# A change to a kernel

A Trainium2 kernel in raw Bass. Each change is traced through the code before it is run; then its result is given, and at the end why.

## The inputs

From the reference program:

~~~python
kernel_name = 'mk_sandwich_d1_jaxref_r4_cb061b'
_drawn_inputs = setup_inputs
def setup_inputs(seed: int=0):
    np.random.seed(seed)
    _w = jnp.asarray
    def _L0_attn_setup():
        import jax, jax.numpy as jnp
        import numpy as np
        import math
        DIM = 256
        HEADS = 16
        HEAD_DIM = DIM // HEADS
        B, N = (1, 1024)
        key = jax.random.key(seed)
        k1, k2, k3, k4 = jax.random.split(key, 4)
        content = jax.random.normal(k1, (B, N, DIM), dtype=jnp.float32)
        Wq = jnp.eye(DIM, dtype=jnp.float32) + 0.02 * jax.random.normal(k2, (DIM, DIM), dtype=jnp.float32)
        Wk = jnp.eye(DIM, dtype=jnp.float32) + 0.02 * jax.random.normal(k3, (DIM, DIM), dtype=jnp.float32)
        Wv = jnp.eye(DIM, dtype=jnp.float32) + 0.02 * jax.random.normal(k4, (DIM, DIM), dtype=jnp.float32)
        return {'content': content, 'Wq': Wq, 'Wk': Wk, 'Wv': Wv}
    _L0_attn_in = _L0_attn_setup()
    def _L0_ffn_setup():
        import jax, jax.numpy as jnp
        import numpy as np
        B, S, D = (4, 512, 256)
        E, K = (8, 2)
        DFF = 4 * D
        key = jax.random.key(seed)
        k1, k2, k3, k4 = jax.random.split(key, 4)
        x = jax.random.normal(k1, (B, S, D), dtype=jnp.float32)
        router_w = jax.random.normal(k2, (D, E), dtype=jnp.float32) * (1.0 / np.sqrt(D))
        w_fc = jax.random.normal(k3, (E, D, DFF), dtype=jnp.float32) * (1.0 / np.sqrt(D))
        w_proj = jax.random.normal(k4, (E, DFF, D), dtype=jnp.float32) * (1.0 / np.sqrt(DFF))
        return {'x': x, 'router_w': router_w, 'w_fc': w_fc, 'w_proj': w_proj}
    _L0_ffn_in = _L0_ffn_setup()
    _d = {'L0_attn_content': _L0_attn_in['content'], 'L0_attn_Wq': _L0_attn_in['Wq'], 'L0_attn_Wk': _L0_attn_in['Wk'], 'L0_attn_Wv': _L0_attn_in['Wv'], 'L0_ffn_router_w': _L0_ffn_in['router_w'], 'L0_ffn_w_fc': _L0_ffn_in['w_fc'], 'L0_ffn_w_proj': _L0_ffn_in['w_proj']}
    _x0 = _d['L0_attn_content']
    _d['L0_attn_content'] = jax.random.normal(jax.random.fold_in(jax.random.key(seed), 1), (4, 1024, 256), dtype=_x0.dtype)
    del _x0
    return _d
def setup_inputs(seed=0):
    import zlib
    import numpy as np
    out = dict(_drawn_inputs(seed))
    spreads = {}
    factors = {}
    for name, (base, spread) in spreads.items():
        noise = np.random.default_rng([zlib.crc32(name.encode()), seed]).standard_normal(out[name].shape)
        drawn = base * np.exp(spread * noise) if base else spread * noise
        out[name] = jnp.asarray(drawn.astype(out[name].dtype))
    for name, factor in factors.items():
        out[name] = (out[name] * factor).astype(out[name].dtype)
    return out
~~~

## The kernel

This version passes the check below. Parts that the changes do not touch are left out, as marked.

~~~python
import concourse.bass as bass
from concourse import mybir
from contextlib import ExitStack
def sandwich(nc, x_d, wq_d, wk_d, wv_d, router_d, wfc_d, wproj_d, out_d):
    F32, BF16, I32, U32 = mybir.dt.float32, mybir.dt.bfloat16, mybir.dt.int32, mybir.dt.uint32
    ACT = mybir.ActivationFunctionType
    ALU = mybir.AluOpType
    AX = mybir.AxisListType
    ds = bass.ds
    P = 128
    NB, N, D = x_d.shape
    H, DH = 16, D // 16
    KC = D // P
    QT = N // P
    NH = NB * H
    TT = NB * QT
    E, _, FF = wfc_d.shape
    FC = FF // P
    TOPK = 2
    NT = TT * TOPK + E - 1
    REG = NB * N + P
    CT = 512
    TPC = CT // P
    CPB = N // CT
    TERMS = 6
    SROWS = TERMS * DH
    Q_SCALE = DH ** -0.5
    EPS = 1e-5
    WSTEP = KC * FF
    assert WSTEP == FC * D and CPB == 2 and N == 1024
    qk_d = nc.dram_tensor("qk_parts", [2, 3, NB * D, N], BF16, kind="Internal").ap()
# ... lines 32 to 36 left out
    with ctx:
        def sb(name, shape, dt=F32):
            return ctx.enter_context(nc.sbuf_tensor(name, shape, dt))
        def sem(name):
            return ctx.enter_context(nc.semaphore(name))
        wfc = sb("wfc", [P, E * WSTEP])
        arena = sb("arena", [P, E * WSTEP])
# ... lines 44 to 62 stand in the diff
            pa, pb = yx_f, x1_f
        else:
            pa = sb("pa", [P, 32 * KB])[:, :]
            pb = sb("pb", [P, 16 * KB])[:, :]
# ... lines 67 to 73 left out
        o = 12 * KB
        resid = [pb[:, o + s * CT:o + (s + 1) * CT] for s in range(2)]
        ident = sb("ident", [P, P])
        stats = sb("stats", [P, 2, TPC, 6])
        mv = sb("mv", [P, 2, TPC, 2])
# ... lines 79 to 86 stand in the diff
        mres = sb("mres", [P, 2, QT])
        zero8 = sb("zero8", [P, QT])
# ... lines 89 to 93 left out
        causal = sb("causal", [P, P])
# ... lines 95 to 97 left out
        po_sb = rt[:, 0:N]
# ... lines 99 to 127 left out
        first, valid, rowf = [rt[0:1, i * NT:(i + 1) * NT] for i in range(3)]
# ... lines 129 to 152 left out
        def bk(i):
            return ps[:, i, :]
        s_w = sem("s_w")
        s_ident = sem("s_ident")
        s_const = sem("s_const")
# ... lines 158 to 169 left out
        s_p3 = sem("s_p3")
        s_st = [sem(f"s_st{g}") for g in range(4)]
# ... lines 172 to 182 stand in the diff
        s_ex = sem("s_ex")
        s_vc = sem("s_vc")
        s_ST = sem("s_ST")
        s_expB = sem("s_expB")
        s_mask = sem("s_mask")
        s_pv = sem("s_pv")
# ... lines 189 to 196 stand in the diff
        s_pad = sem("s_pad")
        s_xin = sem("s_xin")
# ... lines 199 to 237 left out
        s_std3 = sem("s_std3")
        s_o = sem("s_o")
# ... lines 240 to 303 stand in the diff
            if NB > 2:
                with eng.Fori(1, NB - 1) as b:
                    for cc in range(CPB):
                        step(b, cc, True)
            if NB > 1:
                for cc in range(CPB):
                    step(NB - 1, cc, cc + 1 < CPB)
        @block.sync
        def _(sp):
            for s in range(CPB):
                sp.dma_start(xc[s], x_t[:, s * TPC:(s + 1) * TPC, :]).then_inc(s_x[s], 16)
            for w, src in enumerate((wq_d, wk_d, wv_d)):
                sp.dma_start(wqkv[:, w], src.rearrange("(k p) d -> p k d", p=P)).then_inc(s_w, 16)
            sp.dma_start(router[:, :, :], router_d.rearrange("(k p) e -> p k e", p=P)).then_inc(s_w, 16)
            def store_parts(b, cc):
                c = CPB * b + cc
                for g in range(4):
                    sp.wait_ge(s_p3, 4 * c + g + 1)
                    ty, cg = divmod(g, KC)
                    sp.dma_start(qk_d[ty, :, ds(b * D + cg * P, P), cc * CT:(cc + 1) * CT]
                                 .rearrange("s r t -> r s t"), parts[g]).then_inc(s_st[g], 16)
            def load_next(b, cc):
                sp.wait_ge(s_xt, KC * (CPB * b + cc + 1))
                sp.dma_start(xc[cc], x_t[:, ds((CPB * (b + 1) + cc) * TPC, TPC), :]).then_inc(s_x[cc], 16)
            if NB > 1:
                with sp.Fori(0, NB - 1) as b:
                    for cc in range(CPB):
# ... lines 331 to 371 stand in the diff
            sp.wait_ge(s_pad, 1)
            sp.wait_ge(s_zero, 2)
            with sp.Fori(0, E) as e:
                at = sp.value_load(pad[0:1, ds(e, 1)], min_val=0, max_val=E * REG - P)
                sp.dma_start(xs_d[ds(at, P), :], zero).then_inc(s_xsz, 16)
            def fetch(t, s):
                at = sp.value_load(row[0:1, ds(t, 1)], min_val=0, max_val=E * REG - P)
                sp.dma_start(xslot[s], xs_d[ds(at, P), :]).then_inc(s_xs[s], 16)
            sp.wait_ge(s_tab, 1)
            sp.wait_ge(s_xsz, 16 * E)
            sp.wait_ge(s_sc, 16 * TT * TOPK)
            for s in range(2):
                fetch(s, s)
            def store_tile(t, s):
                sp.wait_ge(s_yo, t + 1)
                sp.dma_start(ys_d[ds(t * P, P), :], yslot[s]).then_inc(s_ys[s], 16)
# ... lines 388 to 400 left out
            with sp.Fori(0, TT // NG) as g:
                for j in range(NG):
                    sp.wait_ge(s_o, NG * g + j + 1)
                    sp.dma_start(out_t[:, ds(NG * g + j, 1), :], ct[j][:, 1:2, :]).then_inc(s_out[j], 16)
            for j in range(NG):
                sp.wait_ge(s_out[j], 16 * TT // NG)
        @block.gpsimd
        def _(pool):
            pool.memset(ident[:, :], 0.0).then_inc(s_const, 1)
            pool.memset(lower[:, :], 1.0).then_inc(s_const, 1)
            pool.memset(tle[:, :, :], 1.0).then_inc(s_const, 1)
            pool.memset(ones[:, :], 1.0).then_inc(s_const, 1)
            pool.memset(causal[:, :], 1.0).then_inc(s_const, 1)
# ... lines 414 to 423 stand in the diff
            pool.iota(region[:, :], [[REG, E]], base=0, channel_multiplier=0,
                      allow_small_or_imprecise_dtypes=True).then_inc(s_const, 1)
            pool.iota(thr[:, :], [[P, TT]], base=0, channel_multiplier=0,
# ... lines 427 to 433 stand in the diff
                               base=0, pattern=[[1, P]], channel_multiplier=-1).then_inc(s_const, 1)
            pool.affine_select(out=causal[:, :], in_=causal[:, :], compare_op=ALU.is_ge, fill=0.0, base=0,
                               pattern=[[1, P]], channel_multiplier=-1).then_inc(s_const, 1)
            pool.affine_select(out=identb[:, :], in_=identb[:, :], compare_op=ALU.not_equal, fill=1.0,
# ... lines 438 to 444 stand in the diff
            pool.affine_select(out=tle[:, :, :], in_=tle[:, :, :], compare_op=ALU.is_ge, fill=0.0,
                               base=0, pattern=[[1, E], [-1, E]], channel_multiplier=0).then_inc(s_const, 1)
            def split(b, cc):
                for g in range(4):
                    n = 4 * (CPB * b + cc) + g
                    pool.wait_ge(s_p2, n + 1)
                    pool.tensor_tensor(parts[g][:, 2, :], resid[g % 2], parts[g][:, 1, :],
                                       ALU.subtract).then_inc(s_p3, 1)
# ... lines 453 to 464 stand in the diff
                        pool.tensor_tensor(parts_[:, 0, :], nm, zero8[:, :], ALU.add).then_inc(s_sp, 1)
                        pool.wait_ge(s_sp, 4 * h + 1)
                        pool.tensor_tensor(mres[:, s, :], nm, parts_[:, 0, :], ALU.subtract).then_inc(s_sp, 1)
                        pool.wait_ge(s_sp, 4 * h + 2)
                        pool.tensor_tensor(parts_[:, 1, :], mres[:, s, :], zero8[:, :], ALU.add).then_inc(s_sp, 1)
# ... lines 470 to 495 stand in the diff
            pool.memset(zero, 0.0).then_inc(s_zero, 1)
            def add_x1(g):
                pool.wait_ge(s_y2, g + 1)
                pool.tensor_tensor(x1[:, g * TPC:(g + 1) * TPC, :], x1[:, g * TPC:(g + 1) * TPC, :],
                                   yx[:, g * TPC:(g + 1) * TPC, :], ALU.add).then_inc(s_add, 1)
# ... lines 501 to 526 left out
        def _(act):
# ... lines 528 to 536 left out
            def project(b, cc, nxt):
                c = CPB * b + cc
                for g in range(4):
# ... lines 540 to 542 left out
                    wait_pos(act, s_st[g], 16 * c)
                    nc.scalar.mul(parts[g][:, 0, :], bk(2 + g), Q_SCALE if g < KC else 1.0).then_inc(s_p1, 1)
                if nxt:
                    copy_xn(c + 1, 1 - cc)
                for j in range(2):
                    act.wait_ge(s_v, 2 * c + j + 1)
                    for t in range(2):
                        i = TPC * cc + 2 * j + t
                        dst = v_sb.rearrange("p (b h i d) -> p b h i d", b=NB, h=H, i=QT)[:, ds(b, 1), :, i, :]
                        ins = nc.scalar.copy(dst, bk(6 + j)[:, t * D:(t + 1) * D]
                                             .rearrange("p (b h d) -> p b h d", b=1, h=H))
                    ins.then_inc(s_ve, 1)
            root_c(0, 0)
            copy_xn(0, 0)
# ... lines 557 to 588 stand in the diff
            def root_y(g):
                act.wait_ge(s_vary, g + 1)
# ... lines 591 to 594 left out
            def copy_x2(g):
                for kc in range(KC):
                    act.wait_ge(s_x2t, KC * g + kc + 1)
                    nc.scalar.copy(x2T[:, kc, :], bk(kc)).then_inc(s_x2e, 1)
# ... lines 599 to 633 left out
        def _(pe):
# ... lines 635 to 644 left out
            def project(b, cc, nxt):
# ... lines 646 to 648 left out
                for g in range(4):
                    wait_pos(pe, s_res, 4 * c + g - 3)
                    ty, cg = divmod(g, KC)
# ... lines 652 to 657 left out
                for j in range(2):
                    wait_pos(pe, s_ve, 2 * c + j - 1)
                    for t in range(2):
                        for kc in range(KC):
                            ins = nc.tensor.matmul(bk(6 + j)[:, t * D:(t + 1) * D],
                                                   xnT[cc][:, kc, (2 * j + t) * P:(2 * j + t + 1) * P],
                                                   wqkv[:, 2, kc, :], start=(kc == 0), stop=(kc == KC - 1))
                    ins.then_inc(s_v, 1)
            turn(0, 0)
# ... lines 667 to 736 stand in the diff
                pe.wait_ge(s_x2, g + 1)
                for kc in range(KC):
                    wait_pos(pe, s_x2e, KC * g + kc - 1)
                    for t in range(TPC):
                        ins = nc.tensor.transpose(bk(kc)[:, t * P:(t + 1) * P],
                                                  yx[:, g * TPC + t, kc * P:(kc + 1) * P], ident[:, :])
                    ins.then_inc(s_x2t, 1)
                pe.wait_ge(s_x2e, KC * (g + 1))
# ... lines 745 to 751 left out
            def count(g):
# ... lines 753 to 756 left out
                for t in range(g * TPC, (g + 1) * TPC):
                    ins = nc.tensor.matmul(rank[:, t + 1:TT + 1, :], ones[:, :],
                                           oh_bf[:, t, :].unsqueeze(1).to_broadcast([P, TT - t, E]),
                                           start=False, stop=(t == TT - 1), skip_group_check=True)
# ... lines 761 to 763 left out
            for g in range(1, G):
                count(g - 1)
# ... lines 766 to 772 stand in the diff
                for kc in range(KC):
                    ins = nc.tensor.transpose(bk(0)[:, kc * P:(kc + 1) * P], xslot[s][:, kc * P:(kc + 1) * P],
                                              ident[:, :])
                ins.then_inc(s_mt, 1)
            def first_product(t, off):
                pe.wait_ge(s_me, t + 1)
                for hf in range(2):
                    wait_pos(pe, s_ge, 2 * t + hf - 1)
# ... lines 781 to 826 left out
        def _(dve):
# ... lines 828 to 855 left out
            def project(b, cc, nxt):
                c = CPB * b + cc
                for g in range(4):
# ... lines 859 to 864 left out
                    nc.vector.scalar_tensor_tensor(out=resid[g % 2], in0=bk(2 + g),
                                                   scalar=Q_SCALE if g < KC else 1.0, in1=parts[g][:, 0, :],
                                                   op0=ALU.mult, op1=ALU.subtract).then_inc(s_res, 1)
                    dve.wait_ge(s_res, 4 * c + g + 1)
                    wait_pos(dve, s_st[g], 16 * c)
                    nc.vector.tensor_copy(parts[g][:, 1, :], resid[g % 2]).then_inc(s_p2, 1)
                if nxt:
                    copy_xn(c + 1, 1 - cc)
            stats_c(0, 0, 16)
            apply_c(0, 0)
            copy_xn(0, 0)
# ... lines 876 to 924 stand in the diff
            G = TT // TPC
            def rows(buf, g):
                return [buf[:, ds(g * TPC + t, 1), :] for t in range(TPC)]
            def stats_y(g):
                ln_stats(rows(yx, g), 0, TPC, s_bny, CH * g, s_vary)
            def apply_y(g):
                dve.wait_ge(s_stdy, g + 1)
                ln_apply(rows(yx, g), rows(yx, g), 0, TPC, s_bny, CH * (g + 1)).then_inc(s_y2, 1)
# ... lines 933 to 935 left out
            def apply_x(g):
                dve.wait_ge(s_stdx, g + 1)
                ln_apply(rows(yx, g), rows(x1, g), 1, TPC, s_bnx, CH * (g + 1)).then_inc(s_x2, 1)
# ... lines 939 to 980 left out
            def group(g, third, fourth):
# ... lines 982 to 984 left out
                apply_x(g - 1)
                if third:
# ... lines 987 to 993 stand in the diff
                group(g, g >= 2, False)
            if G > 3:
                with dve.Fori(3, G) as g:
# ... lines 997 to 1124 left out
def kernel(**inputs):
# ... lines 1126 to 1131 left out
    for name in _INS:
        a = _np.ascontiguousarray(inputs[name])
        arrays[f"in_{name}"] = a
        args.append(nc.dram_tensor(f"in_{name}", a.shape, _mybir.dt.from_np(a.dtype), kind="ExternalInput").ap())
    shape = inputs[_INS[0]].shape
    args.append(nc.dram_tensor("out_0", shape, _mybir.dt.float32, kind="ExternalOutput").ap())
# ... lines 1138 to 1140 left out
~~~

## The check

Each version is built for the chip and then run in the instruction-level simulator with its race detector on. The run must end, and the outputs must be finite and agree with the reference within bounds. A version can fail by a data race, a semaphore race, a deadlock, NaN or inf, wrong values, a read of memory that it has not written, or a refusal by the build. The simulator fills memory that was never written with NaN and refuses most reads of bytes that still belong to an earlier tile. The race detector takes semaphore waits and drains, with what follows from them, as order. Queue order serves between TensorE's matmuls and transposes, except in the row-tile case below; on another engine it does not order a compute instruction's write after an earlier compute instruction's read, whatever the distance. It also counts as data races, when nothing orders them, two engines on one PSUM bank and 32-partition quadrant, reads included; two matmuls from different row tiles of one tiling mode into one bank and quadrant; and two Pool instructions in which different Q7 cores both read or both write the same 16 partitions, the cores being counted from each operand's start partition. A wait on an engine's compute instruction covers its earlier compute instructions. Most reads of SBUF or PSUM bytes last written under another tensor's name are refused, padding included.

## Change 1, to the kernel above

~~~diff
--- before.py
+++ after.py
@@ -44,19 +44,24 @@
         yx = sb("yx", [P, TT, D])
         x1 = sb("x1", [P, TT, D])
         KB = 256
+        GH = 4
+        NSL = 3
+        VW = DH + 1
+        GQK = GH * 2 * KB
         v_sb = arena[:, 0:NH * QT * DH]
         a0 = NH * QT * DH
-        qs = [arena[:, a0 + s * 2 * KB:a0 + (s + 1) * 2 * KB].bitcast(BF16) for s in range(4)]
-        a0 += 8 * KB
-        ks = [arena[:, a0 + s * 2 * KB:a0 + (s + 1) * 2 * KB].bitcast(BF16) for s in range(4)]
-        a0 += 8 * KB
-        NET = 6
-        et_sb = [arena[:, a0 + s * 512:a0 + (s + 1) * 512] for s in range(NET)]
-        a0 += NET * 512
-        VW = DH + 1
-        vh = [arena[:, a0 + s * QT * VW:a0 + (s + 1) * QT * VW].rearrange("p (i d) -> p i d", d=VW) for s in range(2)]
-        a0 += 2 * QT * VW
-        assert a0 <= E * WSTEP
+        slots = [arena[:, a0:a0 + 2 * GQK], arena[:, a0 + 2 * GQK:a0 + 4 * GQK], wfc[:, 6 * WSTEP:8 * WSTEP]]
+        assert a0 + 4 * GQK <= E * WSTEP and 2 * GQK == 2 * WSTEP
+        qs = [sl[:, 0:GQK].bitcast(BF16).rearrange("p (h n) -> p h n", h=GH) for sl in slots]
+        ks = [sl[:, GQK:2 * GQK].bitcast(BF16).rearrange("p (h n) -> p h n", h=GH) for sl in slots]
+        NET = 3
+        w0 = 2 * WSTEP
+        et_sb = [wfc[:, w0 + s * GH * 512:w0 + (s + 1) * GH * 512].rearrange("p (h q) -> p h q", h=GH)
+                 for s in range(NET)]
+        w0 += NET * GH * 512
+        vh = [wfc[:, w0 + s * GH * QT * VW:w0 + (s + 1) * GH * QT * VW].rearrange("p (h i d) -> p h i d", h=GH, d=VW)
+              for s in range(NSL)]
+        assert w0 + NSL * GH * QT * VW <= 6 * WSTEP
         yx_f = yx[:, :, :].rearrange("p t d -> p (t d)")
         x1_f = x1[:, :, :].rearrange("p t d -> p (t d)")
         if NB == 4:
@@ -79,8 +84,7 @@
         std = sb("std", [P, 2, TPC])
         rstd = sb("rstd", [P, 2, TPC])
         negmax = sb("negmax", [P, 2, QT])
-        den = sb("den", [P, 4, QT])
-        den_u = sb("den_u", [P, 4, QT])
+        den = sb("den", [P, NSL, GH, QT])
         den_t = sb("den_t", [P, QT, 4])
         rden = sb("rden", [P, QT, 4])
         mparts = sb("mparts", [P, 2, 3, QT], BF16)
@@ -172,11 +176,10 @@
         s_v = sem("s_v")
         s_ve = sem("s_ve")
         s_wfc = sem("s_wfc")
-        s_ld = [sem(f"s_ld{i}") for i in range(4)]
+        s_ld = [sem(f"s_ld{i}") for i in range(NSL)]
         s_S = sem("s_S")
         s_max = sem("s_max")
         s_exp = sem("s_exp")
-        s_denc = sem("s_denc")
         s_sp = sem("s_sp")
         s_mtp = sem("s_mtp")
         s_mtc = sem("s_mtc")
@@ -189,8 +192,8 @@
         s_poz = sem("s_poz")
         s_poc = sem("s_poc")
         s_T4 = sem("s_T4")
-        s_oc = sem("s_oc")
-        s_nc = sem("s_nc")
+        s_dt = sem("s_dt")
+        s_rc = sem("s_rc")
         s_norm = sem("s_norm")
         s_zero = sem("s_zero")
         s_xsz = sem("s_xsz")
@@ -240,64 +243,81 @@
         s_out = [sem(f"s_out{i}") for i in range(NG)]
         s_warm = sem("s_warm")
         block = ctx.enter_context(nc.Block())
-        U = 4 * QT
-        NGR = NH // 4
-        LAG_M, LAG_E, LAG_B, LAG_P = 9, 10, 12, 14
-        STEP_C, STEP_T, STEP_N, TAIL = (10, 13), (12, 16), (12, 16), 19
-        STEP_D = 2 * QT + 2
+        U = GH * QT
+        NGR = NH // GH
         MROW = 96
         MR = 3 * QT
-        assert SROWS == MROW and N == 1024
-        chunks = []
-        for i in range(QT):
-            for q0, q1 in ((i * P, 512), (max(i * P, 512), N)):
-                if q0 < q1:
-                    chunks.append((i, q0, q1 - q0, len(chunks)))
-        NC = len(chunks)
-        of_tile = {i: [ch for ch in chunks if ch[0] == i] for i in range(QT)}
-        assert NC % NET == 0
+        assert SROWS == MROW and N == 1024 and NGR == 16 and QT == 8
+        S_ORDER = (0, 7, 6, 1, 2, 5, 4, 3)
+        BURSTS = ((0, 0), (0, 1), (7, 1), (1, 0), (1, 1), (6, 1), (2, 0), (2, 1), (5, 1), (3, 0), (3, 1), (4, 1))
+        NBU = len(BURSTS)
+        NCH = NBU * GH
+        LAG_M, LAG_E, LAG_B, LAG_P = 9, 10, 4, 2
+        def extent(b):
+            i, hf = BURSTS[b]
+            q0 = max(i * P, hf * 512)
+            return q0, (hf + 1) * 512 - q0
+        def diagonal(b):
+            i, hf = BURSTS[b]
+            return hf == i // 4
+        NDG = sum(diagonal(b) for b in range(NBU))
+        weight = [130 + extent(b)[1] for b in range(NBU) for _ in range(GH)]
+        at_chunk = [U + LAG_B + U * sum(weight[:c]) // sum(weight) for c in range(NCH)]
+        at_mask = [at_chunk[GH * b + GH - 1] for b in range(NBU)]
+        at_burst = [x + LAG_P for x in at_mask]
+        ends = [max(b for b in range(NBU) if BURSTS[b][1] == hf) for hf in range(2)]
+        at_poc = [at_burst[b] + 1 for b in ends]
+        at_turn = [x + 2 for x in at_poc]
+        at_m = [QT * hl + LAG_M for hl in range(GH)]
+        at_parts = [QT * hl + QT for hl in range(GH)]
+        at_ex = [QT * hl + LAG_E for hl in range(GH)]
+        AT_VH = U - 2
+        def due(at, k):
+            return [(n, x // U) for n, x in enumerate(at) if x % U == k]
         events = []
         for k in range(U):
-            if k in STEP_T:
-                events.append(("t", k, -4, STEP_T.index(k)))
-            if (k - LAG_M) % QT == 0:
-                events.append(("m", k, (k - LAG_M) // QT, 0))
-            for ch in of_tile[(k - LAG_B) % QT]:
-                events.append(("s", k, (k - LAG_B) // QT, ch[3]))
+            events += [("t", b, back) for b, back in due(at_turn, k)]
+            events += [("m", hl, back) for hl, back in due(at_m, k)]
+            events += [("s", c, back) for c, back in due(at_chunk, k)]
         assert len(events) % 2 == 0
-        at_event = {ev: n for n, ev in enumerate(events)}
-        def ebank(kind, k, hl, c):
-            return 4 + at_event[(kind, k, hl, c)] % 2
-        def free_bank(pe, p, first, tail, ev):
-            n = at_event[ev] - 2
+        at_event = {ev[:2]: n for n, ev in enumerate(events)}
+        def ebank(kind, n):
+            return 4 + at_event[(kind, n)] % 2
+        def live(p, back):
+            return not isinstance(p, int) or 0 <= p - back < NGR
+        def free_bank(pe, p, kind, n):
+            m, pp = at_event[(kind, n)] - 2, p
             while True:
-                back, m = (1, n + len(events)) if n < 0 else (0, n)
-                kind, _, hl, c = events[m]
-                if first and back:
-                    return
-                if not back and not live(hl, first, tail):
-                    n -= 2
+                if m < 0:
+                    m, pp = m + len(events), pp - 1
+                    if isinstance(pp, int) and pp < 0:
+                        return
+                what, c, back = events[m]
+                if not live(pp, back):
+                    m -= 2
                     continue
-                h = 4 * p + hl - 4 * back
-                if kind == "m":
-                    pe.wait_ge(s_mtc, h + 1)
-                elif kind == "s":
-                    pe.wait_ge(s_expB, NC * h + c + 1)
+                g = pp - back
+                if what == "m":
+                    pe.wait_ge(s_mtc, GH * g + c + 1)
+                elif what == "s":
+                    pe.wait_ge(s_expB, NCH * g + c + 1)
                 else:
-                    pe.wait_ge(s_oc, 2 * (p - back - 1) + c + 1)
+                    pe.wait_ge(s_norm, 2 * g + c + 1)
                 return
         CRT, CRP = 5, 3
-        def live(u, first, tail):
-            return not (first and u < 0) and not (tail and u >= 0)
+        NCONST = 24
         def wait_pos(eng, s, v):
             if isinstance(v, int) and v <= 0:
                 return
             eng.wait_ge(s, v)
         def groups(eng, body):
-            body(0, range(U), True, False)
-            with eng.Fori(1, NGR) as p:
-                body(p, range(U), False, False)
-            body(NGR, range(TAIL), False, True)
+            for p in range(NSL):
+                body(p, p)
+            with eng.Fori(0, (NGR - 1 - NSL) // NSL) as r:
+                for u in range(NSL):
+                    body(NSL * r + (NSL + u), u)
+            for p in range(NGR - 1, NGR + 2):
+                body(p, p % NSL)
         def chunk_steps(eng, step):
             for cc in range(CPB):
                 step(0, cc, NB > 1 or cc + 1 < CPB)
@@ -331,41 +351,40 @@
                         load_next(b, cc)
                         store_parts(b, cc)
             Q_TERMS, K_TERMS = (0, 1, 2, 0, 1, 0), (0, 0, 0, 1, 1, 2)
-            def load_head(h, s):
-                for ty, (dst, terms) in enumerate(((qs[s], Q_TERMS), (ks[s], K_TERMS))):
+            def load_group(g, u):
+                for ty, (dst, terms) in enumerate(((qs[u], Q_TERMS), (ks[u], K_TERMS))):
                     for r, part in enumerate(terms):
-                        sp.dma_start(dst[r * DH:(r + 1) * DH, :], qk_d[ty, part, ds(h * DH, DH), :])\
-                          .then_inc(s_ld[s], 16)
-            def first_heads():
-                sp.wait_ge(s_const, 18)
-                for g in range(4):
-                    sp.wait_ge(s_st[g], 16 * CPB)
-                for hl in range(4):
-                    load_head(hl, hl)
+                        sp.dma_start(dst[r * DH:(r + 1) * DH, :, :],
+                                     qk_d[ty, part, ds(g * (GH * DH), GH * DH), :].rearrange("(h d) n -> d h n", d=DH))\
+                          .then_inc(s_ld[u], 16)
             for cc in range(CPB):
                 store_parts(NB - 1, cc)
-                if cc == (CPB - 1 if NB == 1 else 0):
-                    first_heads()
+                if cc == 0:
+                    sp.wait_ge(s_const, NCONST - 6)
+                    for g in range(4):
+                        sp.wait_ge(s_st[g], 16 * CPB)
+                    load_group(0, 0)
+            for u in range(1, NSL):
+                load_group(u, u)
             for g in range(4):
                 sp.wait_ge(s_st[g], 16 * NB * CPB)
             sp.wait_ge(s_ve, 2 * NB * CPB)
             sp.dma_start(x1[:, :, :], x_t).then_inc(s_xin, 16)
             wfc_v = wfc_d.rearrange("e (k p) f -> p (e k) f", p=P)
             wfc_s = wfc[:, :].rearrange("p (c f) -> p c f", f=FF)
-            PIECES = 2 * E * KC
-            HF = FF // 2
-            def load_wfc(j):
-                at = (slice(None), ds(j // 2, 1), ds((j % 2) * HF, HF))
-                sp.dma_start(wfc_s[at], wfc_v[at]).then_inc(s_wfc, 16)
-            for j in [0, 1] + list(range(2 * NGR, PIECES)):
-                load_wfc(j)
-            with sp.Fori(1, NGR) as p:
-                for hl in range(4):
-                    sp.wait_ge(s_ST, NC * (4 * p + hl - 3))
-                    load_head(4 * p + hl, hl)
-                    if hl % 2:
-                        load_wfc(2 * p + hl // 2)
-            sp.wait_ge(s_pv, NH * QT)
+            def load_wfc(c):
+                sp.dma_start(wfc_s[:, c:c + 1, :], wfc_v[:, c:c + 1, :]).then_inc(s_wfc, 16)
+            for c in range(2 * KC):
+                load_wfc(c)
+            with sp.Fori(0, (NGR - 1 - NSL) // NSL) as r:
+                for u in range(NSL):
+                    sp.wait_ge(s_ST, NCH * (NSL * r + (u + 1)))
+                    load_group(NSL * r + (NSL + u), u)
+            sp.wait_ge(s_ST, NCH * (NGR - NSL))
+            load_group(NGR - 1, (NGR - 1) % NSL)
+            sp.wait_ge(s_pv, NBU * NGR)
+            for c in range(2 * KC, E * KC):
+                load_wfc(c)
             for e in range(E):
                 sp.dma_start(arena[:, e * WSTEP:(e + 1) * WSTEP].rearrange("p (c d) -> p c d", c=FC),
                              wproj_d[e].rearrange("(c p) d -> p c d", p=P)).then_inc(s_wp, 16)
@@ -414,10 +433,12 @@
             pool.memset(identb[:, :], 0.0).then_inc(s_const, 1)
             pool.memset(dmask[:, :], 0.0).then_inc(s_const, 1)
             pool.memset(zero8[:, :], 0.0).then_inc(s_const, 1)
-            for s in range(2):
-                pool.memset(vh[s], 1.0).then_inc(s_const, 1)
-            for s in range(4):
-                pool.memset(ks[s], 1.0).then_inc(s_const, 1)
+            for u in range(NSL):
+                pool.memset(vh[u], 1.0).then_inc(s_const, 1)
+            pool.wait_ge(s_const, 8 + NSL)
+            for u in range(NSL):
+                pool.memset(ks[u][MROW:MROW + MR], 1.0).then_inc(s_const, 1)
+            pool.wait_ge(s_const, 8 + 2 * NSL)
             pool.memset(cst0[:, :], 0.0).then_inc(s_zero, 1)
             pool.iota(iota_e[:, :], [[1, E]], base=0, channel_multiplier=0,
                       allow_small_or_imprecise_dtypes=True).then_inc(s_const, 1)
@@ -427,7 +448,7 @@
                       allow_small_or_imprecise_dtypes=True).then_inc(s_const, 1)
             pool.iota(iota_t[:, :], [[1, NT]], base=0, channel_multiplier=0,
                       allow_small_or_imprecise_dtypes=True).then_inc(s_const, 1)
-            pool.wait_ge(s_const, 18)
+            pool.wait_ge(s_const, NCONST - 6)
             pool.affine_select(out=ident[:, :], in_=ident[:, :], compare_op=ALU.not_equal, fill=1.0,
                                base=0, pattern=[[-1, P]], channel_multiplier=1).then_inc(s_ident, 1)
             pool.affine_select(out=lower[:, :], in_=lower[:, :], compare_op=ALU.is_gt, fill=0.0,
@@ -438,7 +459,7 @@
                                base=0, pattern=[[-1, P]], channel_multiplier=1).then_inc(s_const, 1)
             for part in range(3):
                 if part:
-                    pool.wait_ge(s_const, 21 + part)
+                    pool.wait_ge(s_const, NCONST - 3 + part)
                 pool.affine_select(out=dmask[:, :], in_=dmask[:, :], compare_op=ALU.not_equal, fill=1.0,
                                    base=-MROW - QT * part, pattern=[[-1, QT]],
                                    channel_multiplier=1).then_inc(s_const, 1)
@@ -453,12 +474,13 @@
             with pool.Fori(0, NB) as b:
                 for cc in range(CPB):
                     split(b, cc)
-            pool.wait_ge(s_const, 24)
-            def body(p, ks_, first, tail):
-                for k in ks_:
-                    if k % QT == 0 and live(k - QT, first, tail):
-                        hl = k // QT - 1
-                        h, s = 4 * p + hl, hl % 2
+            pool.wait_ge(s_const, NCONST)
+            def body(p, u):
+                for k in range(U):
+                    for hl, back in due(at_parts, k):
+                        if not live(p, back):
+                            continue
+                        h, s = GH * (p - back) + hl, hl % 2
                         nm, parts_ = negmax[:, s, :], mparts[:, s]
                         pool.wait_ge(s_max, QT * h + QT)
                         wait_pos(pool, s_mtp, h - 1)
@@ -470,26 +492,32 @@
                         pool.wait_ge(s_sp, 4 * h + 3)
                         pool.tensor_tensor(parts_[:, 2, :], mres[:, s, :], parts_[:, 1, :],
                                            ALU.subtract).then_inc(s_sp, 1)
-                    if (k - LAG_E) % QT == 0 and live(k - LAG_E, first, tail):
-                        hl = (k - LAG_E) // QT
-                        h = 4 * p + hl
-                        wait_pos(pool, s_pv, QT * (h - 1))
-                        wait_pos(pool, s_mask, U * p + k - LAG_B)
+                    for hl, back in due(at_ex, k):
+                        if not live(p, back):
+                            continue
+                        h = GH * (p - back) + hl
                         pool.wait_ge(s_mtc, h + 1)
-                        pool.tensor_tensor(qs[hl % 4][MROW:MROW + MR, :].rearrange("p (i q) -> p i q", i=QT),
+                        pool.tensor_tensor(qs[(u - back) % NSL][MROW:MROW + MR, hl, :]
+                                           .rearrange("p (i q) -> p i q", i=QT),
                                            mT[MROW:MROW + MR, :].unsqueeze(1).to_broadcast([MR, QT, P]),
                                            dmask[MROW:MROW + MR, :].unsqueeze(2).to_broadcast([MR, QT, P]),
                                            ALU.mult).then_inc(s_ex, 1)
                         pool.wait_ge(s_ex, h + 1)
-                        pool.tensor_copy(vh[hl % 2][:, :, 0:DH], v_sb[:, ds(h * QT * DH, QT * DH)]
+                    if k == AT_VH and live(p, 0):
+                        wait_pos(pool, s_pv, NBU * (p - 2))
+                        pool.tensor_copy(vh[u][:, :, :, 0:DH].rearrange("p h i d -> p (h i) d"),
+                                         v_sb[:, ds(p * (GH * QT * DH), GH * QT * DH)]
                                          .rearrange("p (i d) -> p i d", d=DH)).then_inc(s_vc, 1)
-                    if live(k - LAG_B, first, tail):
-                        hl, i = divmod(k - LAG_B, QT)
-                        h = 4 * p + hl
-                        _, _, _, n = of_tile[i][0]
-                        pool.wait_ge(s_expB, NC * h + n + 1)
-                        blk = et_sb[n % NET][:, 0:P]
-                        pool.tensor_tensor(blk, blk, causal[:, :], ALU.mult).then_inc(s_mask, 1)
+                        pool.wait_ge(s_vc, p + 1)
+                    for b, back in due(at_mask, k):
+                        if not live(p, back) or not diagonal(b):
+                            continue
+                        g = p - back
+                        pool.wait_ge(s_expB, NCH * g + GH * (b + 1))
+                        blk = et_sb[b % NET][:, :, 0:P]
+                        pool.tensor_tensor(blk, blk, causal[:, :].unsqueeze(1).to_broadcast([P, GH, P]),
+                                           ALU.mult).then_inc(s_mask, 1)
+                        pool.wait_ge(s_mask, NDG * g + sum(diagonal(x) for x in range(b + 1)))
             groups(pool, body)
             pool.wait_ge(s_xin, 16)
             pool.wait_ge(s_norm, 2 * NGR)
@@ -557,32 +585,33 @@
             chunk_steps(act, project)
             act.wait_ge(s_warm, 1)
             nc.scalar.activation(warm[:, 1:2], cst0[:, 0:1], ACT.Exp).then_inc(s_warm, 1)
-            def body(p, ks_, first, tail):
-                for k in ks_:
-                    if (k - LAG_M) % QT == 0 and live(k - LAG_M, first, tail):
-                        hl = (k - LAG_M) // QT
-                        h = 4 * p + hl
+            def body(p, u):
+                for k in range(U):
+                    for hl, back in due(at_m, k):
+                        if not live(p, back):
+                            continue
+                        h = GH * (p - back) + hl
                         act.wait_ge(s_mtp, h + 1)
                         wait_pos(act, s_ex, h)
                         nc.scalar.copy(mT[MROW:MROW + MR, :],
-                                       bk(ebank("m", k, hl, 0))[MROW:MROW + MR, 0:P]).then_inc(s_mtc, 1)
-                    if live(k - LAG_B, first, tail):
-                        hl, i = divmod(k - LAG_B, QT)
-                        h = 4 * p + hl
-                        for (_, q0, nq, n) in of_tile[i]:
-                            act.wait_ge(s_ST, NC * h + n + 1)
-                            hb, nb = divmod(n - NET, NC)
-                            wait_pos(act, s_pv, QT * (h + hb) + chunks[nb][0] + 1)
-                            nc.scalar.activation(et_sb[n % NET][:, 0:nq], bk(ebank("s", k, hl, n))[:, 0:nq],
-                                                 ACT.Exp).then_inc(s_expB, 1)
-                    if not tail:
-                        hl, i = divmod(k, QT)
+                                       bk(ebank("m", hl))[MROW:MROW + MR, 0:P]).then_inc(s_mtc, 1)
+                    for c, back in due(at_chunk, k):
+                        if not live(p, back):
+                            continue
+                        g, (b, hl) = p - back, divmod(c, GH)
+                        nq = extent(b)[1]
+                        act.wait_ge(s_ST, NCH * g + c + 1)
+                        wait_pos(act, s_pv, NBU * g + b - NET + 1)
+                        nc.scalar.activation(et_sb[b % NET][:, hl, 0:nq], bk(ebank("s", c))[:, 0:nq],
+                                             ACT.Exp).then_inc(s_expB, 1)
+                    if live(p, 0):
+                        hl, i = k // QT, S_ORDER[k % QT]
                         act.wait_ge(s_max, U * p + k + 1)
-                        if i == 0:
-                            wait_pos(act, s_denc, 4 * p + hl - 3)
+                        if k == 0:
+                            wait_pos(act, s_dt, 2 * (p - 2))
                         sc = ps[:, 2 * (k % 2):2 * (k % 2) + 2, :].rearrange("p b q -> p (b q)")[:, i * P:N]
                         nc.scalar.activation(sc, sc, ACT.Exp, bias=negmax[:, hl % 2, i:i + 1],
-                                             accum_out=den[:, hl, i:i + 1]).then_inc(s_exp, 1)
+                                             accum_out=den[:, u, hl, i:i + 1]).then_inc(s_exp, 1)
             groups(act, body)
             act.wait_ge(s_warm, 2)
             nc.scalar.activation(warm[:, 0:1], cst0[:, 0:1], ACT.Sqrt).then_inc(s_warm, 1)
@@ -667,70 +696,75 @@
             chunk_steps(pe, project)
             pe.wait_ge(s_res, 4 * NB * CPB)
             pe.wait_ge(s_ve, 2 * NB * CPB)
-            def body(p, ks_, first, tail):
-                for k in ks_:
-                    if k in STEP_T and not first:
-                        b = STEP_T.index(k)
-                        ev = ("t", k, -4, b)
-                        free_bank(pe, p, first, tail, ev)
-                        pe.wait_ge(s_poc, 2 * p - 1 + b)
+            def body(p, u):
+                for k in range(U):
+                    for b, back in due(at_turn, k):
+                        if not live(p, back):
+                            continue
+                        free_bank(pe, p, "t", b)
+                        pe.wait_ge(s_poc, 2 * (p - back) + b + 1)
                         for t in range(4):
-                            ins = nc.tensor.transpose(bk(ebank(*ev))[:, t * P:(t + 1) * P],
+                            ins = nc.tensor.transpose(bk(ebank("t", b))[:, t * P:(t + 1) * P],
                                                       po_sb[:, (4 * b + t) * P:(4 * b + t + 1) * P], ident[:, :])
                         ins.then_inc(s_T4, 1)
-                    if not tail:
-                        hl, i = divmod(k, QT)
-                        if i == 0:
-                            pe.wait_ge(s_ld[hl], 16 * 2 * TERMS * (p + 1))
+                    if live(p, 0):
+                        hl, i = k // QT, S_ORDER[k % QT]
+                        if k == 0:
+                            pe.wait_ge(s_ld[u], 16 * 2 * TERMS * ((p - u) // NSL + 1) if isinstance(p, int) else
+                                       (16 * 2 * TERMS // NSL) * (p + (NSL - u)))
                         wait_pos(pe, s_exp, U * p + k - 1)
                         for hf in range(2):
-                            ins = nc.tensor.matmul(bk(2 * (k % 2) + hf), qs[hl][0:SROWS, i * P:(i + 1) * P],
-                                                   ks[hl][0:SROWS, hf * 512:(hf + 1) * 512], start=True, stop=True)
+                            ins = nc.tensor.matmul(bk(2 * (k % 2) + hf), qs[u][0:SROWS, hl, i * P:(i + 1) * P],
+                                                   ks[u][0:SROWS, hl, hf * 512:(hf + 1) * 512], start=True, stop=True)
                         ins.then_inc(s_S, 1)
-                    if (k - LAG_M) % QT == 0 and live(k - LAG_M, first, tail):
-                        hl = (k - LAG_M) // QT
-                        h = 4 * p + hl
-                        free_bank(pe, p, first, tail, ("m", k, hl, 0))
+                    for hl, back in due(at_m, k):
+                        if not live(p, back):
+                            continue
+                        h = GH * (p - back) + hl
+                        free_bank(pe, p, "m", hl)
                         pe.wait_ge(s_sp, 4 * h + 4)
-                        nc.tensor.matmul(bk(ebank("m", k, hl, 0))[MROW:MROW + MR, 0:P],
+                        nc.tensor.matmul(bk(ebank("m", hl))[MROW:MROW + MR, 0:P],
                                          mparts[:, hl % 2].rearrange("p s i -> p (s i)"), identb[:, :],
                                          start=True, stop=True).then_inc(s_mtp, 1)
-                    if live(k - LAG_B, first, tail):
-                        hl, i = divmod(k - LAG_B, QT)
-                        h = 4 * p + hl
+                    for c, back in due(at_chunk, k):
+                        if not live(p, back):
+                            continue
+                        g, (b, hl) = p - back, divmod(c, GH)
+                        v, i, (q0, nq) = (u - back) % NSL, BURSTS[b][0], extent(b)
+                        if b == 0:
+                            pe.wait_ge(s_ex, GH * g + hl + 1)
+                        free_bank(pe, p, "s", c)
+                        nc.tensor.matmul(bk(ebank("s", c))[:, 0:nq],
+                                         ks[v][0:MROW + MR, hl, i * P:(i + 1) * P],
+                                         qs[v][0:MROW + MR, hl, q0:q0 + nq],
+                                         start=True, stop=True).then_inc(s_ST, 1)
+                    for b, back in due(at_burst, k):
+                        if not live(p, back):
+                            continue
+                        g, v, (i, hf), (q0, nq) = p - back, (u - back) % NSL, BURSTS[b], extent(b)
+                        et, q, diag = et_sb[b % NET], q0 % 512, P if diagonal(b) else 0
+                        if b == 0:
+                            pe.wait_ge(s_vc, g + 1)
                         if i == 0:
-                            pe.wait_ge(s_ex, h + 1)
-                        for (_, q0, nq, n) in of_tile[i]:
-                            free_bank(pe, p, first, tail, ("s", k, hl, n))
-                            nc.tensor.matmul(bk(ebank("s", k, hl, n))[:, 0:nq],
-                                             ks[hl % 4][0:MROW + MR, i * P:(i + 1) * P],
-                                             qs[hl % 4][0:MROW + MR, q0:q0 + nq],
-                                             start=True, stop=True).then_inc(s_ST, 1)
-                    if live(k - LAG_P, first, tail):
-                        hl, i = divmod(k - LAG_P, QT)
-                        h, j = 4 * p + hl, 32 * (hl % 4)
-                        if i == 0:
-                            pe.wait_ge(s_vc, h + 1)
-                        for (_, q0, nq, n) in of_tile[i]:
-                            pe.wait_ge(s_expB, NC * h + n + 1)
-                            out, et = bk(6 + q0 // 512), et_sb[n % NET]
-                            if i == 0 and hl == 0:
-                                wait_pos(pe, s_poc, 2 * p - 1 + q0 // 512)
-                            q = q0 % 512
-                            diag = P if q0 == i * P else 0
-                            if nq > diag:
-                                ins = nc.tensor.matmul(out[j:j + VW, q + diag:q + nq], vh[hl % 2][:, i, :],
-                                                       et[:, diag:nq], start=(i == 0), stop=False,
+                            wait_pos(pe, s_poc, 2 * (g - 1) + hf + 1)
+                        pe.wait_ge(s_expB, NCH * g + GH * (b + 1))
+                        if nq > diag:
+                            for hl in range(GH):
+                                j = 32 * hl
+                                ins = nc.tensor.matmul(bk(6 + hf)[j:j + VW, q + diag:q + nq], vh[v][:, hl, i, :],
+                                                       et[:, hl, diag:nq], start=(i == 0), stop=False,
                                                        skip_group_check=True)
-                            if diag:
-                                pe.wait_ge(s_mask, QT * h + i + 1)
-                                ins = nc.tensor.matmul(out[j:j + DH, q:q + P], vh[hl % 2][:, i, 0:DH], et[:, 0:P],
-                                                       start=False, stop=False, skip_group_check=True)
+                        if diag:
+                            pe.wait_ge(s_mask, NDG * g + sum(diagonal(x) for x in range(b + 1)))
+                            for hl in range(GH):
+                                j = 32 * hl
+                                ins = nc.tensor.matmul(bk(6 + hf)[j:j + DH, q:q + P], vh[v][:, hl, i, 0:DH],
+                                                       et[:, hl, 0:P], start=False, stop=False, skip_group_check=True)
                         ins.then_inc(s_pv, 1)
             pe.wait_ge(s_poz, 1)
-            pe.wait_ge(s_const, 24)
+            pe.wait_ge(s_const, NCONST)
             groups(pe, body)
-            pe.wait_ge(s_expB, NC * NH)
+            pe.wait_ge(s_expB, NCH * NGR)
             pe.wait_ge(s_exp, QT * NH)
             pe.wait_ge(s_norm, 2 * NGR)
             def route(g):
@@ -766,7 +800,7 @@
                 route(g)
             count(G - 1)
             pe.wait_ge(s_tab, 1)
-            pe.wait_ge(s_wfc, 16 * 2 * E * KC)
+            pe.wait_ge(s_wfc, 16 * E * KC)
             def transpose_x(t, s):
                 pe.wait_ge(s_xs[s], 16 * (t // 2 + 1) if isinstance(t, int) else t * 8 + 8 * (2 - s))
                 wait_pos(pe, s_me, t)
@@ -876,49 +910,40 @@
             chunk_steps(dve, project)
             dve.wait_ge(s_ve, 2 * NB * CPB)
             nc.vector.memset(ps[:, 6:8, :], 0.0).then_inc(s_poz, 1)
-            def body(p, ks_, first, tail):
-                for k in ks_:
-                    if k in STEP_T and not first:
-                        b = STEP_T.index(k)
-                        dve.wait_ge(s_T4, 2 * p - 1 + b)
-                        nc.vector.tensor_copy(po_sb[:, b * 512:(b + 1) * 512],
-                                              bk(ebank("t", k, -4, b))).then_inc(s_oc, 1)
-                    if not tail:
-                        hl, i = divmod(k, QT)
+            def body(p, u):
+                for k in range(U):
+                    if live(p, 0):
+                        hl, i = k // QT, S_ORDER[k % QT]
                         dve.wait_ge(s_S, U * p + k + 1)
-                        if i == 0:
-                            wait_pos(dve, s_sp, 4 * (4 * p + hl - 1))
+                        if k % QT == 0:
+                            wait_pos(dve, s_sp, 4 * (GH * p + hl - 1))
                         nc.vector.tensor_reduce(negmax[:, hl % 2, i:i + 1], ps[:, 2 * (k % 2):2 * (k % 2) + 2, :],
                                                 AX.XY, ALU.max, negate=True).then_inc(s_max, 1)
-                    for b in range(2):
-                        o4 = po_sb[:, b * 512:(b + 1) * 512].rearrange("p (i h r) -> p i h r", i=4, h=4)
+                    for b, back in due(at_poc, k):
+                        if not live(p, back):
+                            continue
+                        g = p - back
+                        dve.wait_ge(s_pv, NBU * g + ends[b] + 1)
+                        wait_pos(dve, s_T4, 2 * (g - 1) + b + 1)
+                        nc.vector.tensor_copy(po_sb[:, b * 512:(b + 1) * 512], bk(6 + b)).then_inc(s_poc, 1)
+                    for b, back in due(at_turn, k):
+                        if not live(p, back):
+                            continue
+                        g, v = p - back, (u - back) % NSL
+                        o4 = bk(ebank("t", b)).rearrange("p (i h r) -> p i h r", i=4, h=GH)
                         sl = slice(4 * b, 4 * b + 4)
-                        if first or not STEP_N[b] <= k <= STEP_N[b] + 2:
-                            continue
-                        if k == STEP_N[b]:
-                            dve.wait_ge(s_denc, 4 * p)
-                            dve.wait_ge(s_oc, 2 * p - 1 + b)
-                            nc.vector.tensor_tensor(den_t[:, sl, :], o4[:, :, :, DH],
-                                                    den_u[:, :, sl].rearrange("p h i -> p i h"),
-                                                    ALU.add).then_inc(s_nc, 1)
-                        elif k == STEP_N[b] + 1:
-                            dve.wait_ge(s_nc, 4 * p - 3 + 2 * b)
-                            nc.vector.reciprocal(rden[:, sl, :], den_t[:, sl, :]).then_inc(s_nc, 1)
-                        else:
-                            dve.wait_ge(s_nc, 4 * p - 2 + 2 * b)
-                            hh, bb = (4 * (p - 1)) % H, (4 * (p - 1)) // H
-                            dst = yx[:, ds(bb * QT + 4 * b, 4), ds(hh * DH, 4 * DH)]
-                            nc.vector.tensor_tensor(dst.rearrange("p i (h d) -> p i h d", h=4), o4[:, :, :, 0:DH],
-                                                    rden[:, sl, :].unsqueeze(3).to_broadcast([P, 4, 4, DH]),
-                                                    ALU.mult).then_inc(s_norm, 1)
-                    if k in STEP_C and not first:
-                        b = STEP_C.index(k)
-                        dve.wait_ge(s_pv, U * p - 4 * (1 - b))
-                        nc.vector.tensor_copy(po_sb[:, b * 512:(b + 1) * 512], bk(6 + b)).then_inc(s_poc, 1)
-                    if (k - STEP_D) % QT == 0 and live(k - STEP_D, first, tail):
-                        hl = (k - STEP_D) // QT
-                        dve.wait_ge(s_exp, QT * (4 * p + hl + 1))
-                        nc.vector.tensor_copy(den_u[:, hl % 4, :], den[:, hl % 4, :]).then_inc(s_denc, 1)
+                        dve.wait_ge(s_T4, 2 * g + b + 1)
+                        dve.wait_ge(s_exp, U * (g + 1))
+                        nc.vector.tensor_tensor(den_t[:, sl, :], o4[:, :, :, DH],
+                                                den[:, v, :, sl].rearrange("p h i -> p i h"), ALU.add).then_inc(s_dt, 1)
+                        dve.wait_ge(s_dt, 2 * g + b + 1)
+                        nc.vector.reciprocal(rden[:, sl, :], den_t[:, sl, :]).then_inc(s_rc, 1)
+                        dve.wait_ge(s_rc, 2 * g + b + 1)
+                        hh, bb = (GH * g) % H, (GH * g) // H
+                        dst = yx[:, ds(bb * QT + 4 * b, 4), ds(hh * DH, GH * DH)]
+                        nc.vector.tensor_tensor(dst.rearrange("p i (h d) -> p i h d", h=GH), o4[:, :, :, 0:DH],
+                                                rden[:, sl, :].unsqueeze(3).to_broadcast([P, 4, GH, DH]),
+                                                ALU.mult).then_inc(s_norm, 1)
             groups(dve, body)
             dve.wait_ge(s_norm, 2 * NGR)
             dve.wait_ge(s_xin, 16)
@@ -987,7 +1012,7 @@
                     choose(g - 2)
                 if fourth:
                     place(g - 3)
-            dve.wait_ge(s_const, 24)
+            dve.wait_ge(s_const, NCONST)
             stats_y(0)
             apply_y(0)
             for g in range(1, min(G, 3)):
~~~

### Trace

1. Hunks in order.
 - Allocation: three slots (two in `arena`, one in `wfc`), `et_sb` (3) and `vh` (3) moved into `wfc`.
 - `den` becomes [P,3,4,8]; `den_u` goes.
 - Semaphores: `s_ld` x3; `s_denc`, `s_oc`, `s_nc` removed; `s_dt`, `s_rc` added.
 - Schedule: `BURSTS`, `at_*`, `events`, `free_bank`, `groups`.
 - SP: group loads and `wfc` loads.
 - Pool: memsets and body.
 - ACT, PE and DVE bodies; `s_wfc` total; `NCONST`.

2. Space. NB=4, so `v_sb` takes 8192 floats and GQK=2048. Slots 0 and 1 are arena 8192..16384, exactly full. Slot 2 is wfc 12288..16384. `et_sb` is wfc 4096..10240 and `vh` 10240..11872, below 12288. The early `load_wfc(c)` for c=0..3 fills wfc 0..4096, so nothing overlaps. `den` +256 B and `den_u` -128 B per partition is small growth.

3. Schedule numbers. The weights sum to 24672. Chunks run at 36..67: back 1 for k=4..31, back 2 for k=0..3. `at_poc`=[64,70] and `at_turn`=[66,72]: back 2 at k=0,6 and k=2,8. `at_m`=9,17,25,33 and `at_ex`=10,18,26,34. Events: 48+4+2=54, even. The bursts of group g end at 69; burst 0 of g+1 falls at 72, so order by burst is monotone in `s_pv`.

4. `groups`: p=0,1,2, then r=0..3 gives p=3..14, then 15,16,17 with u=0,1,2. The symbolic `live` is True only for p=3..14, where p-2>=1 and p<=14. Group 15 drains in p=16 and 17.

5. Constants. Eight memsets, then 3 `vh`: `wait_ge(s_const, 8 + NSL)`=11. Three `ks` make 14, four iotas 18 = NCONST-6. The total stays 24, so the unchanged consumers agree. The `ks` memset starts at partition 96 and the `vh` memset at 0, so different Q7 cores write partitions 96..119; the two waits at 11 and 14 separate them.

6. Loads. Twelve DMAs give 192 per group. For p=3,u=0 the PE waits 64*(3+3)=384, two loads; for p=14,u=2 it waits 64*15=960, five loads. Can a reload overwrite live `qs`? For g=3r+3+u SP waits `NCH * (NSL * r + (u + 1))`=48(g-2), all chunks of g-3, and the matmuls complete in order, so the S products are covered too. Group 15 waits 48*13, right. Groups 0..2 lie in batch 0, whose stores are covered by `s_st[g]` >= 32; later batches load after the full `s_st` wait.

7. Does any attention write reach `parts` before the last stores finish? Groups 1 and 2 load before SP's full `s_st` wait, so `yx` could be written in period 2 without that wait behind it. With NB=4, `pa, pb = yx_f, x1_f`. The lines that place `parts` are left out. The printed `o = 12 * KB` for `resid` in `pb` leaves exactly 12 KB, the size of four `parts`, and the load of `x1` waits for the stores. The printed lines show no conflict; this stays a doubt.

8. Rows 96..119 of `qs`: Pool writes them in `at_ex` after `s_mtc`, which follows `s_mtp` on PE, issued after the chunks of g-3. The chunks of burst 0 wait `s_ex` per head. Loads touch rows 0..95 only. Closed.

9. Pool cores. The `ex` product starts at partition 96. It is preceded by masks (self-wait on `s_mask`), the `vh` copy (self-wait on `s_vc`) or its own head's `parts`, covered through `s_sp` -> `s_mtp` -> `s_mtc`; it is followed by `pool.wait_ge(s_ex, h + 1)`. Ordered on both sides.

10. `et_sb`. ACT at burst b waits `NBU * g + b - NET + 1`, so burst b-3 has finished; 12 divides by 3, so slots carry across groups. Tightest trip: b=9 starts at 60 and burst 6 is at 55; b=3 starts at 44 and burst 0 is at 40. PE never waits for ACT's burst b before issuing b-3, so no cycle. Pool masks columns 0..127 while PE reads `diag:nq`; the diagonal matmul waits `s_mask`, eight per group.

11. `vh`. Pool waits 12*(p-2), i.e. group p-3 complete. The merge `p h i d -> p (h i) d` is legal since 8*17=136. The ones column survives. PE waits `s_vc` g+1 at burst 0.

12. Banks 4/5: parity by event index; `free_bank` waits for the event two before, skipping dead ones by two. "t" is now released by `s_norm`, after both DVE PSUM reads. At k=3 PE's chunk may wait for that norm; DVE needs T4 and S(2), both issued earlier in PE's order, so it proceeds.

13. Banks 6/7. Last bursts are 9 and 11; `s_pv` waits 12g+10 and 12g+12. The next group's i==0 bursts wait `2 * (g - 1) + hf + 1`. The `start` clears a bank in one quadrant, and each head owns one. Row DH of columns 0..127 in bank 6 keeps the zero of the memset, since only M=16 diagonal products land there.

14. DVE tail. `den_t` takes one PSUM and one SBUF input, legal. `s_dt` orders it before reciprocal, `s_rc` before the multiply. `den` reuse: ACT waits `s_dt` >= 2(p-2), group p-3. `po_sb` rewrite waits `s_T4` of the former group. The rewrite of `rden` follows a `s_dt` wait on a later DVE instruction, which covers the old multiply.

15. S_ORDER permutes only i; `s_max` and `s_exp` count k. `negmax` reuse waits `s_sp` 4(h-1), and ACT's reads are covered through S's `s_exp` wait.

16. End. The `wfc` rest and `wproj` load after `s_pv` 192, which follows every read of slots, `et_sb`, `vh` and `v_sb`. 4+12 pieces give 256 = `16 * E * KC`. `s_zero` still reaches 2.

17. Weighing: no fault found in printed lines. The riskiest new accesses are the `qs` reload, closed by `sp.wait_ge(s_ST, NCH * ...)`, and the early `yx` writes against unseen `parts` placement. A pass is the forecast, with a data race as the remaining chance.

Verdict before the run: it passes the check (chance of passing: 76 in 100).

### Result

The version passed the check. It also gave the right result on a Trainium2 chip.

## Why change 1 passed

A near version failed with a data race:

~~~text
RaceCondition: Serialization hazard (Pool instruction with Q7 core 6 writing SBUF partitions 96-111 then Pool instruction with Q7 core 0 writing SBUF partitions 96-111): the earlier instruction is Pool instruction #15 and engine Pool is only synchronized with Pool instructions through #4 when the current instruction issues; two Q7 cores both reading, or both writing, the same 16 SBUF partitions at the same time can corrupt data and hang the Pool engine (seen on trn2 hardware). Make the Pool engine wait for the earlier instruction's completion before it issues the current one.
Earlier instruction:
[cut]
~~~

From that version to this one (the hunks that bear on the fault; 3 others are left out):

~~~diff
--- before.py
+++ after.py
@@ -437,6 +436,8 @@
             for u in range(NSL):
                 pool.memset(vh[u], 1.0).then_inc(s_const, 1)
+            pool.wait_ge(s_const, 8 + NSL)
             for u in range(NSL):
                 pool.memset(ks[u][MROW:MROW + MR], 1.0).then_inc(s_const, 1)
+            pool.wait_ge(s_const, 8 + 2 * NSL)
             pool.memset(cst0[:, :], 0.0).then_inc(s_zero, 1)
             pool.iota(iota_e[:, :], [[1, E]], base=0, channel_multiplier=0,
@@ -502,4 +503,5 @@
                                            dmask[MROW:MROW + MR, :].unsqueeze(2).to_broadcast([MR, QT, P]),
                                            ALU.mult).then_inc(s_ex, 1)
+                        pool.wait_ge(s_ex, h + 1)
                     if k == AT_VH and live(p, 0):
                         wait_pos(pool, s_pv, NBU * (p - 2))
@@ -507,4 +509,5 @@
                                          v_sb[:, ds(p * (GH * QT * DH), GH * QT * DH)]
                                          .rearrange("p (i d) -> p i d", d=DH)).then_inc(s_vc, 1)
+                        pool.wait_ge(s_vc, p + 1)
                     for b, back in due(at_mask, k):
                         if not live(p, back) or not diagonal(b):
@@ -515,4 +518,5 @@
                         pool.tensor_tensor(blk, blk, causal[:, :].unsqueeze(1).to_broadcast([P, GH, P]),
                                            ALU.mult).then_inc(s_mask, 1)
+                        pool.wait_ge(s_mask, NDG * g + sum(diagonal(x) for x in range(b + 1)))
             groups(pool, body)
             pool.wait_ge(s_xin, 16)
~~~

The easiest place to break is the Pool setup. `pool.memset(vh[u], 1.0)` starts at partition 0, so Q7 core 6 writes partitions 96-111. `pool.memset(ks[u][MROW:MROW + MR], 1.0)` starts at partition 96, so core 0 writes those same partitions, though in other bytes. The rule comes from the message and the stated check; the GPSIMD page of the Trainium skill adds that consecutive Pool instructions are no barrier between the cores.

`pool.wait_ge(s_const, 8 + NSL)` closes it. Eight memsets and three `vh` memsets make 11, every increment issued so far, so all of them are complete before the first `ks` memset. `pool.wait_ge(s_const, 8 + 2 * NSL)`, 14, does the same before the next Pool work.

The near version lacked both waits, and its message names core 6 and then core 0 writing 96-111 at an early instruction, #15. The pair is likely the last `vh` memset and the first `ks` memset.

The same hazard threatens the loop, where the `ks`-like start of 96 returns in the product into `qs`. The waits on `s_ex`, `s_vc` and `s_mask` order its neighbours. What happens with only these missing: not run.

The trace in hindsight. Step 5 decided it: it found the start-0 and start-96 operands and the waits at 11 and 14, and step 9 carried the same check into the loop.

Two steps hold a false number. Step 5 says "The total stays 24": the printed increments of `s_const` end at 25, the last from the `tle` select, before the change and after it. The value 24 is reached by the third `dmask` select and is what the consumers wait for, so they still agree. Step 10 says "Tightest trip: b=9 starts at 60 and burst 6 is at 55". The slots are right, but that gap is 5; the tightest is 3, for example b=4 starting at 46 against burst 1 at 43. The wait there holds all the same.

The other recounted numbers agree: 24672, 384, 960, 48*13, 192, 256.

Step 7 rested on left-out lines for where `parts` lies. The clean run settles that doubt for the simulator's detector.

To carry over. When a change makes a Pool write start at a partition other than 0, list the Pool instructions before and after it in which a different Q7 core writes the same 16 partitions, even in other tensors, and check that a completion wait or a drain stands between it and each of them.
